# A change to a kernel

A Trainium2 kernel in raw Bass. Each change is traced through the code before it is run; then its result is given, and at the end why.

## The inputs

From the reference program:

~~~python
kernel_name = 'mk_decoder_postln_d2_seqx_r8_5334b3'
~~~

The reference program's inputs, by name, type and shape:

~~~text
x: float32 [16, 128, 256]
ctx_2048: float32 [16, 128, 256]
L0_attn_W: float32 [512, 256]
L0_attn_b: float32 [512]
L0_xattn_ssm_kernel: float32 [16, 256]
L0_xattn_D: float32 [16]
L0_ffn_select_weight: float32 [8, 256, 8]
L0_ffn_select_mean_diff: float32 [8, 256]
L0_ffn_imp_center: float32 [8]
L0_ffn_imp_slope: float32 [8]
L0_ffn_lora_update: float32 [8, 256, 8]
L0_ffn_lora_degen: float32 [8, 256, 8]
L0_ffn_bias_w: float32 [8, 256]
L0_ffn_debias_w: float32 [8, 256]
L1_attn_Wq: float32 [256, 256]
L1_attn_Wk: float32 [64, 256]
L1_attn_Wv: float32 [64, 256]
L1_attn_Wo: float32 [256, 256]
L1_xattn_ln_w: float32 [256]
L1_xattn_ln_b: float32 [256]
L1_xattn_wq: float32 [2048, 256]
L1_xattn_wq_scale: float32 []
L1_xattn_q_in_scale: float32 [256]
L1_xattn_wqx: float32 [2048, 256]
L1_xattn_wqx_scale: float32 []
L1_xattn_qx_in_scale: float32 [256]
L1_xattn_wk: float32 [1024, 256]
L1_xattn_wk_scale: float32 []
L1_xattn_k_in_scale: float32 [256]
L1_xattn_wv: float32 [1024, 256]
L1_xattn_wv_scale: float32 []
L1_xattn_v_in_scale: float32 [256]
L1_xattn_w_kv_x: float32 [2048, 256]
L1_xattn_qln_w: float32 [128]
L1_xattn_qln_b: float32 [128]
L1_xattn_kln_w: float32 [128]
L1_xattn_kln_b: float32 [128]
L1_xattn_qxln_w: float32 [128]
L1_xattn_qxln_b: float32 [128]
L1_xattn_kxln_w: float32 [128]
L1_xattn_kxln_b: float32 [128]
L1_xattn_wproj: float32 [256, 4096]
L1_xattn_proj_w_scale: float32 []
L1_xattn_proj_in_scale: float32 []
L1_xattn_proj_smooth: float32 [4096]
L1_ffn_w_gate: float32 [256, 8]
L1_ffn_w1: float32 [8, 256, 512]
L1_ffn_w3: float32 [8, 256, 512]
L1_ffn_w2: float32 [8, 512, 256]
~~~

## The kernel

This version passes the check below. Parts that the changes do not touch are left out, as marked.

~~~python
import numpy as np
import concourse.bass as bass
from concourse import mybir
from contextlib import ExitStack
F32, F32R, BF16 = mybir.dt.float32, mybir.dt.float32r, mybir.dt.bfloat16
I32, U16 = mybir.dt.int32, mybir.dt.uint16
ACT = mybir.ActivationFunctionType
ALU = mybir.AluOpType
AX = mybir.AxisListType
B, S, C = 16, 128, 256
P = 128
CB = C // P
TOK = B * S
W512 = 512
NTG = TOK // W512
LN_EPS = 1e-5
WARM_UP = 8
CH, CD = 16, 8
NE0, NS0 = 8, 8
SEL, UPD = NE0 * NS0, NE0 * NS0
FW = SEL + UPD + NE0
HQ, HKV, HD = 16, 4, 16
G, D = 8, 128
UW = 4 * D
# ... lines 25 to 29 left out
E, I = 8, 512
IB = I // P
SOFTCAP = 30.0
PIECE = 2
UP_PIECES = 2 * E // PIECE
ROWS = 32
WARM_UNITS, WARM_PRODUCTS, WARM_AT_END, BY_PE = 4, 7, 10, (0, 2, 3, 7)
# ... lines 37 to 46 left out
class Links:
    def __init__(self, eng, sem):
        self.eng, self.sem, self.base, self.n, self.i, self.per = eng, sem, 0, 0, None, 0
# ... lines 50 to 54 left out
    def __call__(self, ins):
        ins.then_inc(self.sem, 1)
# ... lines 57 to 62 left out
        self.b, self.g, self.n, self.peeled, self.b_par, self.turn = b, g, b * per + g, peeled, b_par, turn
    def before(self, k):
        return not self.peeled or self.n >= k
def skewed(eng, outer, per, stages, peel=1):
    def step(b, g, i=None, j=0):
        for stage, lag in stages:
            at, back = (g - lag) % per, -((g - lag) // per)
            if i is not None:
                stage(Unit(i * peel + (j - back), at, per, False, (j - back) % 2, i + (j - back) // 2))
            elif 0 <= b - back < outer:
                stage(Unit(b - back, at, per, True, (b - back) % 2, (b - back) // 2))
    loops = outer // peel - 1
    for b in range(peel):
        for g in range(per):
            step(b, g)
    if loops:
        with eng.Fori(1, loops + 1) as i:
            for j in range(peel):
                for g in range(per):
                    step(None, g, i, j)
    for b in range(peel * (loops + 1), outer):
        for g in range(per):
            step(b, g)
    for g in range(max(lag for _, lag in stages)):
        step(outer + g // per, g % per)
def build(nc, io, stop=99):
    ctx = ExitStack()
    with ctx:
        held = []
        def sem(name):
            held.append(nc.alloc_semaphore(name=name))
            return held[-1]
        def layer(f, *a, **k):
            f(*a, **k, **args)
            nc.clear_and_free_semaphores(list(held))
            held.clear()
            nc.all_engine_barrier()
        def sbuf(c, name, shape, dt):
            return c.enter_context(nc.sbuf_tensor(name, shape, dt))
        X = sbuf(ctx, "X", [P, B, C], F32)
        XT = sbuf(ctx, "XT", [P, CB, TOK], F32)
        small = sbuf(ctx, "small", [P, NSMALL], F32)
        ident = sbuf(ctx, "ident", [P, P], F32)
        row_stats = sbuf(ctx, "row_stats", [P, B, 6], F32)
        ps = [ctx.enter_context(nc.psum_tensor(f"ps{i}", [P, W512], F32)) for i in range(8)]
        def col(name, k=0):
            a = SMALL[name][0] + k
            return small[:, a:a + 1]
# ... lines 111 to 116 left out
        args = dict(nc=nc, io=io, sem=sem, sbuf=sbuf, X=X, XT=XT, small=small, ident=ident, ps=ps,
                    col=col, cols=cols)
        with ExitStack() as conv_ctx:
            ct = sbuf(conv_ctx, "ct", [P, CB, TOK], F32)
            d_ct = nc.alloc_semaphore(name="context_loaded")
            layer(scan_layer, ct, d_ct)
            layer(norm_layer, "n0", from_channels=True)
            layer(conv_layer, ct, d_ct)
        layer(norm_layer, "n1", from_channels=True)
        if stop > 2:
            layer(routed_layer)
        with ExitStack() as quant_ctx:
            quant = Quant(quant_ctx, sbuf) if stop > 3 else None
            with ExitStack() as causal_ctx:
                causal = CausalWeights(causal_ctx, sbuf, nc) if stop > 3 else None
                if stop > 2:
# ... lines 133 to 140 stand in the diff
        if stop > 5:
            experts = Experts(ctx, sbuf, nc, rows_stored)
            layer(gate_layer, experts)
            layer(moe_layer, experts)
            return
        out_done = sem("out_done")
        with nc.Block() as block:
# ... lines 148 to 151 left out
def norm_layer(tag, nc, io, sem, sbuf, X, XT, small, ident, ps, col, cols, from_channels=False,
               back=True, dst=None, eps=LN_EPS, affine=None, through=None, stats=None, early=None):
    dst = X if dst is None else dst
    ctx = ExitStack()
    HB = B // 2
    with ctx:
        st = stats if stats is not None else sbuf(ctx, tag + "_st", [P, B, 6], F32)
        total, diff, var, rstd, shift, power = (sbuf(ctx, f"{tag}_m{k}", [P, B], F32) for k in range(6))
# ... lines 160 to 175 left out
        with nc.Block() as block:
            if through:
                @block.sync
                def _(sp):
                    halves = [slice(half * HB, half * HB + HB) for half in range(2)]
                    for half, h in enumerate(halves):
                        sp.dma_start(X[:, h, :], through[0][half * HB * P:(half + 1) * HB * P, :].rearrange(
                            "(b p) c -> p b c", p=P)).then_inc(d_in[half], 16)
                    for half, h in enumerate(halves):
# ... lines 185 to 193 left out
            def _(pe):
                if from_channels:
                    for b in range(B):
                        for k in range(CB):
                            mm = pe.transpose(tile(b)[:, k * P:(k + 1) * P], XT[:, k, b * S:(b + 1) * S], ident[:, :])
                        if b % 2:
                            mm.then_inc(s_tok, 1)
                if back and not from_channels:
# ... lines 202 to 217 left out
            def _(act):
                if early is not None:
                    early.pack(act)
                def evacuate(tg):
                    for k in range(CB):
                        act.wait_ge(s_back, tg * 2 + k + 1)
                        out, bank = XT[:, k, tg * W512:(tg + 1) * W512], ps[tg * 2 + k][:, :]
                        if affine:
                            ins = act.activation(out, bank, ACT.Identity, bias=col(affine[1], k), scale=col(affine[0], k))
                        else:
                            ins = act.activation(out, bank, ACT.Copy)
                        ins.then_inc(s_free, 1)
                for half in range(2):
                    act.wait_ge(s_shift, half + 1)
                    for b in range(half * HB + BY_DVE, half * HB + HB):
                        act.activation(dst[:, b, :], tile(b), ACT.Identity, bias=shift[:, b:b + 1],
                                       scale=rstd[:, b:b + 1]).then_inc(s_norma, 1)
# ... lines 235 to 241 left out
            def _(pool):
                pool.memset(power[:, :], -0.5).then_inc(s_cst, 1)
                pool.wait_ge(s_cst, 1)
                for half in range(2):
                    h = slice(half * HB, half * HB + HB)
                    pool.wait_ge(s_var, half + 1)
                    pool.tensor_tensor(rstd[:, h], var[:, h], power[:, h], ALU.pow).then_inc(s_rstd, 1)
# ... lines 249 to 251 left out
            def _(dve):
                link = Links(dve, s_link)
                def statistics(half):
                    if through:
                        dve.wait_ge(d_in[half], 16)
                    if stats is None:
                        for b in range(half * HB, half * HB + HB):
                            if from_channels and b % 2 == 0:
                                dve.wait_ge(s_tok, b // 2 + 1)
                            ins = dve.bn_stats(st[:, b, :], tile(b))
# ... lines 262 to 284 left out
def scan_layer(ct, d_ct, nc, io, sem, sbuf, X, XT, small, ident, ps, col, cols):
    ctx = ExitStack()
    with ctx:
# ... lines 288 to 295 left out
        with nc.Block() as block:
# ... lines 297 to 318 left out
            def _(act):
                for tg in range(NTG):
                    if tg >= 2:
                        act.wait_ge(s_scan, 2 * (tg - 1))
                    for m in range(4):
                        act.wait_ge(s_mm, 4 * tg + m + 1)
                        out = (gate if m < CB else val)[:, tg % 2, m % CB, :]
                        act.activation(out, ps[(tg % 2) * 4 + m][:, :], ACT.Sigmoid if m < CB else ACT.Tanh,
                                       bias=col("ab", m)).then_inc(s_act, 1)
            @block.gpsimd
            def _(pool):
                pool.memset(ident[:, :], 0.0).then_inc(s_id, 1)
# ... lines 331 to 352 left out
def conv_layer(ct, d_c, nc, io, sem, sbuf, X, XT, small, ident, ps, col, cols):
    ctx = ExitStack()
    with ctx:
# ... lines 356 to 364 left out
        s_sum, s_mean, s_shift, s_fold = (sem("b_" + n) for n in ("sum", "mean", "shift", "fold"))
# ... lines 366 to 369 left out
        def head(u):
            return u.b * 4 + u.g // 2
        with nc.Block() as block:
# ... lines 373 to 385 left out
            def _(pool):
# ... lines 387 to 391 left out
                def products(u):
# ... lines 393 to 395 left out
                    for k in range(CB):
                        c = ct_v[:, k, half:half + HB, bass.ds(head(u) * CD, CD)]
                        ins = pool.tensor_tensor(kv[:, u.g % 2, k, :].rearrange("p (b j i) -> p b j i", j=CD, i=CD),
                                                 c.unsqueeze(3).to_broadcast([P, HB, CD, CD]),
                                                 c.unsqueeze(2).to_broadcast([P, HB, CD, CD]), ALU.mult)
                    ins.then_inc(s_kv, 1)
                skewed(pool, CH // 4, 8, [(products, 0)])
            @block.tensor
            def _(pe):
                def conv(u):
                    pe.wait_ge(s_kv, u.n + 1)
                    if u.g % 2 == 0:
                        pe.wait_ge(s_tz, head(u) + 1)
# ... lines 409 to 416 left out
            def _(dve):
# ... lines 418 to 424 left out
                def queries(u):
# ... lines 426 to 441 left out
                dve.tensor_tensor(XT[:, :, :], XT[:, :, :], res[:, :, :], ALU.add).then_inc(s_add, 1)
                dve.wait_ge(s_add, 1)
def routed_layer(nc, io, sem, sbuf, X, XT, small, ident, ps, col, cols):
    ctx = ExitStack()
    with ctx:
# ... lines 447 to 449 left out
        pr = sbuf(ctx, "pr", [P, CB, FW], F32)
# ... lines 451 to 468 left out
        s_one, s_pr, s_cm, s_cst, s_mm, s_u, s_z, s_ex, s_mk, s_t, s_te, s_o, s_x, s_link = (
            sem("c_" + n) for n in ("one", "pr", "cm", "cst", "mm", "u", "z", "ex", "mk", "t", "te", "o", "x", "link"))
        def over(a, n):
            return a.unsqueeze(2).to_broadcast([P, B, n])
        with nc.Block() as block:
# ... lines 474 to 484 left out
            def _(pool):
                pool.memset(ones[:, :], 1.0)
                for n in range(NE0):
                    ins = pool.memset(prio[:, n:n + 1], float(NE0 - n))
                ins.then_inc(s_one, 1)
# ... lines 490 to 519 left out
            def _(act):
                for b in range(B):
                    ins = act.activation(sq[:, b, :], X[:, b, :], ACT.Square, accum_out=xx[:, b:b + 1])
                ins.then_inc(s_sq, 1)
                act.wait_ge(s_z, 1)
                act.activation(gt[:, :, :], sc[:, :, :], ACT.Exp, scale=-1.0).then_inc(s_ex, 1)
                for q in range(B // 4):
                    act.wait_ge(s_t, q + 1)
                    act.activation(mkt[:, 4 * q:4 * q + 4, :],
                                   ps[q][0:UPD + NE0, :].rearrange("p (b s) -> p b s", b=4), ACT.Copy).then_inc(s_te, 1)
            @block.vector
            def _(dve):
# ... lines 532 to 540 left out
                dve.tensor_tensor(pr[:, :, SEL + UPD:FW], m, m, ALU.mult).then_inc(s_pr, 1)
# ... lines 542 to 545 left out
                for q in range(B // 2):
# ... lines 547 to 550 left out
                    ins = dve.tensor_copy(xm[:, 2 * q:2 * q + 2, :], bank[:, :, SEL + UPD:FW])
# ... lines 552 to 577 left out
                for h in range(2):
                    bs = slice(h * 8, h * 8 + 8)
                    ins = dve.tensor_tensor(mk[:, bs, 0:UPD].rearrange("p b (n s) -> p b n s", s=NS0),
                                            u_[:, bs, SEL:SEL + UPD].rearrange("p b (n s) -> p b n s", s=NS0),
                                            mk[:, bs, UPD:UPD + NE0].unsqueeze(3).to_broadcast([P, 8, NE0, NS0]), ALU.mult)
                ins.then_inc(s_mk, 1)
# ... lines 584 to 589 left out
class CausalWeights:
    def __init__(self, ctx, sbuf, nc):
        self.wq = sbuf(ctx, "d_wq", [P, CB, C], F32)
        self.wk = sbuf(ctx, "d_wk", [P, CB, P], F32)
        self.wv = sbuf(ctx, "d_wv", [P, CB, HKV * HD], F32)
        self.wo = sbuf(ctx, "d_wo", [P, 2, C], F32)
        self.wide_q = sbuf(ctx, "wide_q", [P, CB, HQ // HKV * P], F32)
        self.wide_k = sbuf(ctx, "wide_k", [P, CB, P], F32)
        self.identb = sbuf(ctx, "identb", [P, P], BF16)
        self.mask = sbuf(ctx, "mask", [P, HQ // HKV, P], BF16)
# ... lines 600 to 602 left out
        self.LOADS = 16 * (3 + HKV)
    def load(self, sp, io):
        for name, dst in (("d_wq", self.wide_q), ("d_wk", self.wide_k), ("d_wv", self.wv)):
            sp.dma_start(dst[:, :, :], io[name].rearrange("(k p) n -> p k n", p=P)).then_inc(self.loaded, 16)
        for h in range(HKV):
            sp.dma_start(self.wo[h * 32:(h + 1) * 32, :, :],
                         io["d_wo"][h * 64:(h + 1) * 64, :].rearrange("(t r) n -> r t n", r=32)).then_inc(self.loaded, 16)
    def pack(self, act):
        act.wait_ge(self.loaded, self.LOADS)
        for k in range(CB):
            for r in range(2):
                wide = self.wide_q[:, k, :].rearrange("p (t r h s) -> p r t h s", t=2, r=2, h=HKV)[:, r, :, :, 0:HD]
                act.activation(self.wq[:, k, :].rearrange("p (t h r d) -> p r t h d", t=2, h=HKV, r=2)[:, r, :, :, :],
                               wide, ACT.Copy).then_inc(self.packed, 1)
        for r in range(2):
            act.activation(self.wk[:, :, :].rearrange("p k (h r d) -> p r k h d", h=HKV, r=2)[:, r, :, :, :],
                           self.wide_k[:, :, :].rearrange("p k (h s) -> p k h s", h=HKV)[:, :, :, 0:HD],
                           ACT.Copy).then_inc(self.packed, 1)
    def fill(self, pool):
# ... lines 622 to 625 left out
        pool.affine_select(out=self.mask[:, :, :], in_=self.mask[:, :, :], compare_op=ALU.is_ge, fill=-1e30,
                           base=0, pattern=[[0, HQ // HKV], [-1, P]], channel_multiplier=1).then_inc(self.filled, 1)
# ... lines 628 to 631 left out
        self.b, self.n, self.par = b, b, b % 2
def causal_layer(held_weights, row_stats, quant, nc, io, sem, sbuf, X, XT, small, ident, ps, col, cols):
    ctx = ExitStack()
    with ctx:
        QB = HQ // HKV
        ROWS = P // HKV
        own = held_weights
        identb, mask, v = own.identb, own.mask, own.v
        side = sbuf(ctx, "side", [P, 2, HKV], F32)
# ... lines 641 to 643 left out
        neg = sbuf(ctx, "neg", [P, 2, HKV, QB], F32)
        pr = sbuf(ctx, "d_pr", [P, 2, HKV, QB, P], F32)
        tot = sbuf(ctx, "d_tot", [P, 2, HKV, QB], F32)
        rec = sbuf(ctx, "rec", [P, 2, HKV, QB], F32)
        pt = sbuf(ctx, "pt_", [P, HKV, 2, 2, P], F32)
        cxt = sbuf(ctx, "cxt", [P, 2, 2, P], F32)
        weights = Weights("sw_", quant, 0, io, sem, sbuf, ctx)
# ... lines 651 to 657 stand in the diff
        def head(u, h):
            return HKV * u.b + h + 1
        def batches(stages):
            for step in range(B + max(lag for _, lag in stages)):
                for stage, lag in stages:
                    if 0 <= step - lag < B:
                        stage(Batch(step - lag))
        with nc.Block() as block:
# ... lines 666 to 670 left out
            def _(pool):
                def normalise(h):
                    def stage(u):
                        pool.wait_ge(s_rc, head(u, h))
                        pool.tensor_tensor(pr[:, u.par, h, :, :], pr[:, u.par, h, :, :],
                                           rec[:, u.par, h, :].unsqueeze(2).to_broadcast([P, QB, P]), ALU.mult
                                           ).then_inc(s_pn, 1)
                    return stage
                def low(u):
                    i = u.b - 4
                    if 0 <= i < PIECES:
# ... lines 682 to 688 stand in the diff
                pe.wait_ge(own.packed, 6)
                pe.wait_ge(own.filled, 2)
                def project(u):
                    x = XT[:, :, u.b * S:(u.b + 1) * S]
                    if u.b >= 1:
                        pe.wait_ge(s_q, u.b)
                        pe.wait_ge(s_k, u.b)
# ... lines 696 to 702 left out
                    for k in range(CB):
                        mm = pe.matmul(bP[:, VALUES:VALUES + HKV * HD], x[:, k, :], own.wv[:, k, :],
                                       start=(k == 0), stop=(k == CB - 1))
                    mm.then_inc(s_mm, 1)
                def masks(heads):
                    def stage(u):
                        for h in heads:
                            if u.b >= 1:
                                pe.wait_ge(s_ex, HKV * (u.b - 1) + h + 1)
                            pe.matmul(bS[h][:, :], identb[:, :], mask[:, :, :].rearrange("p t k -> p (t k)"),
                                      start=True, stop=False)
                    return stage
                def scores(u):
                    pe.wait_ge(s_q, u.b + 1)
                    pe.wait_ge(s_k, u.b + 1)
                    for t in range(2):
                        for h in range(HKV):
                            mm = pe.matmul(bS[h][:, t * C:(t + 1) * C], qt[rows(h), u.par, t, :],
                                           kd[rows(h), u.par, :, :].rearrange("p r k -> p (r k)"), start=False, stop=(t == 1))
                    mm.then_inc(s_s, 1)
# ... lines 723 to 737 stand in the diff
                        for h in range(HKV):
                            mm = pe.matmul(bF[rows(h), 0:C], v[:, u.b % 3, :, :].rearrange("p r n -> p (r n)")[
                                :, r * P + h * ROWS:r * P + (h + 1) * ROWS], pt[:, h, :, r, :], start=(r == 0), stop=(r == 1))
                    mm.then_inc(s_c, 1)
                def out(u):
                    pe.wait_ge(s_cc, u.b + 1)
# ... lines 744 to 751 stand in the diff
                def values(u):
                    act.wait_ge(s_mm, u.b + 1)
                    act.wait_ge(s_q, u.b + 1)
                    if u.b >= 3:
                        act.wait_ge(s_c, u.b - 2)
                    act.activation(v[:, u.b % 3, :, 0:P].rearrange("p r (h s) -> p r h s", h=HKV)[:, :, :, 0:HD],
                                   bP[:, VALUES:VALUES + HKV * HD].rearrange("p (h d) -> p h d", h=HKV).unsqueeze(1)
                                   .to_broadcast([P, 2, HKV, HD]), ACT.Copy).then_inc(s_v, 1)
                def exps(u):
# ... lines 761 to 767 stand in the diff
                        ins.then_inc(s_ex, 1)
                def high(u):
                    i = u.b - 4
                    if 0 <= i < PIECES:
# ... lines 772 to 778 stand in the diff
                                  ).then_inc(s_side, 1)
                dve.wait_ge(s_side, 1)
                dve.tensor_reduce(side1[:, :], side[:, :, :], AX.X, ALU.add).then_inc(s_side, 1)
                quant.constants(dve, col, cols)
                dve.wait_ge(s_side, 2)
                def queries(u):
                    if u.b >= 2:
                        dve.wait_ge(s_s, u.b - 1)
                    dve.tensor_scalar(qt[:, u.par, :, :].rearrange("p t s -> p (t s)"), bP[:, 0:C], float(HD) ** -0.5, None,
                                      ALU.mult).then_inc(s_q, 1)
                def keys(u):
# ... lines 790 to 794 left out
                def maximum(h):
                    def stage(u):
                        dve.wait_ge(s_s, u.b + 1)
                        dve.tensor_reduce(neg[:, u.par, h, :], bS[h][:, :].rearrange("p (t k) -> p t k", t=QB),
                                          AX.X, ALU.max, negate=True).then_inc(s_mx, 1)
                    return stage
                def reciprocal(h):
                    def stage(u):
                        dve.wait_ge(s_ex, head(u, h))
                        if u.b >= 2:
                            dve.wait_ge(s_pn, HKV * (u.b - 2) + h + 1)
                        dve.reciprocal(rec[:, u.par, h, :], tot[:, u.par, h, :]).then_inc(s_rc, 1)
# ... lines 807 to 817 stand in the diff
                        dve.wait_ge(s_o, u.b - 1)
                    dve.tensor_copy(cxt[:, u.par, :, :].rearrange("p t s -> p (t s)"), bF[:, 0:C]).then_inc(s_cc, 1)
                def residual(u):
                    dve.wait_ge(s_o, u.b + 1)
# ... lines 822 to 831 stand in the diff
    total = sbuf(ctx, "head_sums", [P, 2, PIECES, 4], F32)
    for w in range(2 * PAIRS):
        cross, p = divmod(w, PAIRS)
        act.dma_start(st[:, w, :, :], io["wcross" if cross else "wself"][2 * p:2 * p + 2, :, :].rearrange(
            "g (k p) n -> p (g k) n", p=P)).then_inc(d_raw[w], 16)
    for j, (si, sw) in enumerate((("sq", "wsq"), ("sk", "wsk"), ("sv", "wsv"), ("sqx", "wsqx"))):
        act.activation(fold[:, j, :], cols(si), ACT.Copy, scale=col(sw)).then_inc(s_fold, 1)
    act.wait_ge(s_fold, 4)
    heads = [(i, h) for i in range(PIECES) for h in range(4 if i < CB else 2)]
    for w in range(2 * PAIRS):
        cross = w // PAIRS
        act.wait_ge(d_raw[w], 16)
        for i, h in heads:
            x = st[:, w, i, h * D:(h + 1) * D]
            j = 1 if i >= CB else 3 if cross else 0
            scale = 1.0 if cross and i >= CB else fold[:, j, i % CB:i % CB + 1]
            act.activation(x, x, ACT.Copy, scale=scale, accum_out=total[:, w % 2, i, h:h + 1]).then_inc(s_sum, 1)
        for i in range(CB, PIECES):
            if not cross:
                x = st[:, w, i, 2 * D:UW]
                act.activation(x, x, ACT.Copy, scale=fold[:, 2, i % CB:i % CB + 1]).then_inc(s_shift, 1)
        act.wait_ge(s_sum, len(heads) * (w + 1))
        act.activation(total[:, w % 2, 0:CB, :], total[:, w % 2, 0:CB, :], ACT.Copy, scale=-1.0 / D).then_inc(s_mean, 1)
        act.activation(total[:, w % 2, CB:PIECES, 0:2], total[:, w % 2, CB:PIECES, 0:2], ACT.Copy, scale=-1.0 / D
                       ).then_inc(s_mean, 1)
        act.wait_ge(s_mean, 2 * w + 2)
# ... lines 858 to 863 left out
class Weights:
    def __init__(self, tag, quant, first, io, sem, sbuf, ctx):
        self.quant, self.first, self.io = quant, first, io
# ... lines 867 to 870 left out
    def count(self, w, i, pieces=PIECES):
        return (w - self.first) * pieces + i + 1
# ... lines 873 to 876 left out
    def load(self, sp, w):
        if w > self.first:
            sp.wait_ge(self.s_lo, self.count(w - 1, PIECES - 1))
        sp.dma_start(self.st[:, :, :], self.io["centred"][w, :, :, :]).then_inc(self.d_w, 16)
    def load_rows(self, sp, w):
        if w > self.first:
# ... lines 883 to 886 left out
    def high(self, act, w, i):
        act.wait_ge(self.d_w, 16 * (w - self.first) + 16)
        act.activation(self.quant.whi[:, w % 2, i // CB, i % CB, :], self.raw(w, i), ACT.Copy).then_inc(self.s_hi, 1)
    def low(self, pool, w, i):
        pool.wait_ge(self.s_hi, self.count(w, i))
        pool.tensor_tensor(self.quant.wlo[:, w % 2, i // CB, i % CB, :], self.raw(w, i),
                           self.quant.whi[:, w % 2, i // CB, i % CB, :].bitcast(F32), ALU.subtract).then_inc(self.s_lo, 1)
    def rows_high(self, act, w, i):
        act.wait_ge(self.d_p, 16 * (w - self.first) + 16)
        act.activation(self.quant.phi[:, w % 2, i, :, :], self.raw_rows(w, i), ACT.Copy).then_inc(self.s_phi, 1)
    def rows_low(self, pool, w, i):
        pool.wait_ge(self.s_phi, self.count(w, i, 2))
        pool.tensor_tensor(self.quant.plo[:, w % 2, i, :, :], self.raw_rows(w, i),
                           self.quant.phi[:, w % 2, i, :, :].bitcast(F32), ALU.subtract).then_inc(self.s_plo, 1)
class Quant:
# ... lines 902 to 910 left out
    def constants(self, dve, col, cols):
        for j, si in enumerate(("sq", "sk", "sv", "sqx")):
            dve.reciprocal(self.inv[:, j, :], cols(si))
        dve.reciprocal(self.invsm[:, :], cols("smooth"))
        dve.tensor_scalar(self.pscale[:, :], col("pin"), col("pw"), None, ALU.mult)
        for h, names in enumerate((("qw", "qb", "kw", "kb"), ("qxw", "qxb", "kxw", "kxb"))):
            for j, name in enumerate(names):
                k = (float(D) ** -0.5 if j < 2 else 1.0) * (1.0 if j % 2 else float(D) ** 0.5)
                ins = dve.tensor_scalar(self.aff[:, h, j:j + 1], col(name), k, None, ALU.mult)
        return ins
def quant_layer(row_stats, quant, rows_stored, nc, io, sem, sbuf, **args):
    args = dict(nc=nc, io=io, sem=sem, sbuf=sbuf, **args)
    XT, cols, col = args["XT"], args["cols"], args["col"]
# ... lines 924 to 932 stand in the diff
def round_codes(ctx, xq, quant, nc, io, sem, sbuf, X, XT, small, ident, ps, col, cols):
    N = 4 * CB
    TILES = TOK // W512
    BY_ACT = TILES // 2
    HALF = TOK // 2
    y = sbuf(ctx, "y0", [P, 3, TOK], BF16)
    p2 = sbuf(ctx, "p20", [P, 2, TOK], BF16)
# ... lines 940 to 942 left out
    s_y, s_clamp, s_power, s_magic, s_signs, s_z, s_acted, s_copied = (
        sem("e_" + n) for n in ("y", "clamp", "power", "magic", "signs", "z", "acted", "copied"))
# ... lines 945 to 948 left out
    with nc.Block() as block:
# ... lines 950 to 972 left out
        def _(act):
            def scaled(n):
                if n >= 3:
                    act.wait_ge(s_z, (n - 2) * TILES)
                act.activation(y[:, n % 3, :], XT[:, n % CB, :], ACT.Copy,
                               scale=quant.inv[:, n // CB, n % CB:n % CB + 1]).then_inc(s_y, 1)
            scaled(0)
            scaled(1)
            for n in range(N):
                if n + 2 < N:
                    scaled(n + 2)
                for q in range(BY_ACT):
                    act.wait_ge(s_z, n * TILES + q + 1)
                    act.activation(code(n, q), bank(n, q), ACT.Copy).then_inc(s_acted, 1)
            act.wait_ge(s_acted, N * BY_ACT)
        @block.vector
        def _(dve):
            halves = [slice(h * HALF, (h + 1) * HALF) for h in range(2)]
            def round_up(n):
# ... lines 992 to 994 left out
                for i, h in enumerate(halves):
                    dve.wait_ge(s_clamp, 2 * n + i + 1)
                    dve.tensor_scalar(p2[:, n % 2, h].bitcast(U16), y[:, n % 3, h].bitcast(U16), 0x7F80, None,
                                      ALU.bitwise_and).then_inc(s_power, 1)
                if n >= 2:
                    dve.wait_ge(s_z, (n - 1) * TILES)
                for i, h in enumerate(halves):
                    dve.wait_ge(s_power, 2 * n + i + 1)
# ... lines 1003 to 1018 left out
        self.slot, self.par, self.place = self.w % 2, n % 2, n % 4
# ... lines 1020 to 1022 left out
    for step in range(units + max(lag for _, lag in stages)):
        for stage, lag in stages:
            if 0 <= step - lag < units:
                stage(Pair(step - lag))
def attention(xq, row_stats, quant, rows_stored, nc, io, sem, sbuf, X, XT, small, ident, ps, col, cols):
    ctx = ExitStack()
    QW = 2 * D
    HEADS = 4
# ... lines 1031 to 1036 left out
    with ctx:
# ... lines 1038 to 1047 left out
        pt = spare[:, 6 * UW:8 * UW].rearrange("p (i n) -> p i n", i=2)
        qkt = sbuf(ctx, "qkt", [P, 2, HEADS + 2, S], F32)
        neg = sbuf(ctx, "neg_", [P, 2, HEADS], F32)
        pr = sbuf(ctx, "pr_", [P, 2, HEADS, S], F32)
# ... lines 1052 to 1057 left out
        mean_var = sbuf(ctx, "row_mean_var", [P, B, 2], F32)
        spread = sbuf(ctx, "row_spread", [P, B], F32)
        scale = sbuf(ctx, "row_scale", [P, B], F32)
        s_row, s_mean, s_spread, s_scale, s_normed = (sem("u_" + n) for n in ("row", "mean", "spread", "scale", "normed"))
# ... lines 1062 to 1064 left out
        (s_cst, s_chi, s_clo, s_q, s_kv, s_stat, s_var, s_rstd, s_qn, s_kvn, s_tq, s_tk, s_qt, s_kt, s_sc, s_neg,
         s_ex, s_rec, s_pn, s_tp, s_pt, s_o, s_y, s_yc, s_p2, s_m, s_t, s_z, s_w, s_x) = (sem(f"u_{n}") for n in names)
# ... lines 1067 to 1069 left out
        def context(u, after):
# ... lines 1071 to 1075 left out
        with nc.Block() as block:
            @block.sync
            def _(sp):
# ... lines 1079 to 1082 left out
                def load_context(u):
# ... lines 1084 to 1088 left out
                    sp.dma_start(raw[:, b % 4, :, :], io["ctxT"].rearrange("(k p) n -> p k n", p=P)[
                        :, :, b * S:(b + 1) * S]).then_inc(d_c[b % 4], 16)
                def store_rows(u):
                    if not u.last:
                        return
                    sp.wait_ge(s_normed, u.b + 1)
                    for name in ("rows_x", "sums"):
                        sp.dma_start(io[name][u.b * S:(u.b + 1) * S, :], X[:, u.b, :]).then_inc(rows_stored, 16)
                in_steps([(load_weights, 0), (load_context, 0), (store_rows, 7)])
            @block.tensor
            def _(pe):
                pe.wait_ge(s_cst, 3)
                def queries(u):
# ... lines 1102 to 1145 left out
                def scores(u):
# ... lines 1147 to 1154 left out
                def turn_p(u):
# ... lines 1156 to 1160 left out
                    mm.then_inc(s_tp, 1)
                def values(u):
# ... lines 1163 to 1191 left out
            def _(act):
                def context_high(u):
# ... lines 1194 to 1198 left out
                    act.activation(columns(CHI, b), raw[:, b % 4, :, :], ACT.Copy).then_inc(s_chi, 1)
# ... lines 1200 to 1210 left out
                def turned_q(u):
# ... lines 1212 to 1215 left out
                    act.activation(qkt[:, u.par, 0:HEADS, :], bTQ[:, :].rearrange("p (h s) -> p h s", h=HEADS),
                                   ACT.Identity, bias=a[:, 1:2], scale=a[:, 0:1]).then_inc(s_qt, 1)
                def turned_k(u):
# ... lines 1219 to 1222 left out
                    act.activation(qkt[:, u.par, HEADS:HEADS + 2, :], bTK[:, 0:2 * S].rearrange("p (h s) -> p h s", h=2),
                                   ACT.Identity, bias=a[:, 3:4], scale=a[:, 2:3]).then_inc(s_kt, 1)
                def exps(u):
# ... lines 1226 to 1228 left out
                    for h in range(HEADS):
                        ins = act.activation(pr[:, u.par, h, :], bS[:, h * S:(h + 1) * S], ACT.Exp,
# ... lines 1231 to 1237 left out
                def scaled(u):
# ... lines 1239 to 1241 left out
                    for h in range(HEADS):
                        head = HEADS * u.w + h
                        ins = act.activation(y[:, u.par, h * S:(h + 1) * S], bO[:, h * S:(h + 1) * S], ACT.Copy,
                                             scale=invsm[:, head:head + 1])
# ... lines 1246 to 1248 left out
            def _(pool):
# ... lines 1250 to 1280 left out
                def normalise(u):
                    pool.wait_ge(s_rec, u.n + 1)
                    pool.tensor_tensor(pr[:, u.par, :, :], pr[:, u.par, :, :],
                                       rec[:, u.par, :].unsqueeze(2).to_broadcast([P, HEADS, S]), ALU.mult).then_inc(s_pn, 1)
# ... lines 1285 to 1299 left out
            def _(dve):
# ... lines 1301 to 1338 left out
                def power(u):
# ... lines 1340 to 1357 left out
                def row_moments(u):
                    if u.last:
                        dve.wait_ge(s_row, u.b + 1)
                        dve.bn_aggr(mean_var[:, u.b, :], row_stats[:, u.b, :]).then_inc(s_mean, 1)
                def row_normed(u):
                    if u.last:
                        dve.wait_ge(s_scale, u.b + 1)
                        dve.tensor_scalar(X[:, u.b, :], X[:, u.b, :], mean_var[:, u.b, 0:1], scale[:, u.b:u.b + 1],
                                          ALU.subtract, ALU.mult).then_inc(s_normed, 1)
# ... lines 1367 to 1372 left out
        self.low = sbuf(ctx, "w_low", [P, 2, E, 2 * I], F32R)
        self.high = sbuf(ctx, "w_high", [P, 2, E, 2 * I], F32R)
# ... lines 1375 to 1452 left out
def moe_layer(experts, nc, io, sem, sbuf, X, XT, small, ident, ps, col, cols):
    ctx = ExitStack()
    NT = moe_tiles()
    low, high, w2 = experts.low, experts.high, experts.w2
# ... lines 1457 to 1459 left out
    with ctx:
# ... lines 1461 to 1463 left out
        for n, inner in ((B, E),) * 7 + ((E, B), (1, E * B), (1, P), (1, P), (NT + 1, E), (1, P)) + ((CHUNK, NT),) * 2 + (
                (CHUNK, 2 * NT),) * 2:
# ... lines 1466 to 1469 left out
        at_tile, values = buf[13:15], buf[15:17]
# ... lines 1471 to 1487 left out
        row = sbuf(ctx, "f_row", [P, 2, B], F32)
# ... lines 1489 to 1505 left out
        stats = sbuf(ctx, "f_stats", [P, B, 6], F32)
        mean_var = sbuf(ctx, "f_mean_var", [P, B, 2], F32)
        fall, spread_, power, rstd, shift = (sbuf(ctx, "f_" + n, [P, B], F32) for n in ("fall", "spread", "power", "rstd", "shift"))
        s_stats, s_mean, s_fall, s_rstd, s_shift, s_by_act, s_by_dve = (sem("f_" + n) for n in (
# ... lines 1510 to 1516 left out
        turns = ps[1:5]
# ... lines 1518 to 1522 left out
        def chunks(q):
            i, e = experts.place(q)
            first = BY_PE.index(q) * PIECE * CB
            return [(first + n * CB + k, (i, e.start + n, slice(k * I, (k + 1) * I))) for n in range(PIECE) for k in range(CB)]
        with nc.Block() as block:
# ... lines 1528 to 1544 left out
            def _(pe):
                def subtract(q):
# ... lines 1547 to 1623 left out
            def _(act):
                act.activation(minus[:, :], ident[:, :], ACT.Copy, scale=-1.0).then_inc(s_minus, 1)
                logits = ps[6][:, :].rearrange("p (i j e) -> p j i e", i=4, e=ROWS)[:, :, :, 0:E]
                act.activation(lg[:, :, :].rearrange("p (j i) e -> p j i e", i=4), logits, ACT.Tanh,
                               scale=1.0 / SOFTCAP).then_inc(s_th, 1)
# ... lines 1629 to 1659 left out
                for q in range(QUARTERS):
                    act.wait_ge(s_shift, q + 1)
                    for b in by_act(q):
                        act.activation(X[:, b, :], X[:, b, :], ACT.Identity, bias=shift[:, b:b + 1],
                                       scale=rstd[:, b:b + 1]).then_inc(s_by_act, 1)
                act.wait_ge(s_by_act, sum(len(by_act(q)) for q in range(QUARTERS)))
            @block.gpsimd
            def _(pool):
                pool.iota(token_i[:, :], pattern=[[P, B]], base=-TOK, channel_multiplier=1).then_inc(s_token, 1)
                for n in range(E):
                    ins = pool.memset(prio[:, n:n + 1], float(E - n))
# ... lines 1671 to 1705 left out
            def _(dve):
# ... lines 1707 to 1803 left out
                def moments(q):
# ... lines 1805 to 1808 left out
                    for b in range(4 * q, 4 * q + 4):
                        ins = dve.bn_aggr(mean_var[:, b, :], stats[:, b, :])
# ... lines 1811 to 1822 left out
def _launch_arrays(i):
# ... lines 1824 to 1837 left out
    ctx = a["ctx_2048"].reshape(TOK, C)
# ... lines 1839 to 1847 left out
    QB, PAD = HQ // HKV, P // HKV
# ... lines 1849 to 1878 left out
~~~

## The check

Each version is built for the chip and then run in the instruction-level simulator with its race detector on. The run must end, and the outputs must be finite and agree with the reference within bounds. A version can fail by a data race, a semaphore race, a deadlock, NaN or inf, wrong values, a read of memory that it has not written, or a refusal by the build. The simulator fills memory that was never written with NaN and refuses most reads of bytes that still belong to an earlier tile. The race detector takes semaphore waits and drains, with what follows from them, as order. Queue order serves between TensorE's matmuls and transposes, except in the row-tile case below; on another engine it does not order a compute instruction's write after an earlier compute instruction's read, whatever the distance. It also counts as data races, when nothing orders them, two engines on one PSUM bank and 32-partition quadrant, reads included; two matmuls from different row tiles of one tiling mode into one bank and quadrant; and two Pool instructions in which different Q7 cores both read or both write the same 16 partitions, the cores being counted from each operand's start partition. A wait on an engine's compute instruction covers its earlier compute instructions. Most reads of SBUF or PSUM bytes last written under another tensor's name are refused, padding included.

## Change 1, to the kernel above

~~~diff
--- before.py
+++ after.py
@@ -133,8 +133,6 @@
                     layer(norm_layer, "n2", early=causal)
                 if stop > 3:
                     layer(causal_layer, causal, row_stats, quant)
-            if stop > 3:
-                layer(norm_layer, "n3", back=False, stats=row_stats)
             if stop > 4:
                 rows_stored = nc.alloc_semaphore(name="rows_stored")
                 layer(quant_layer, row_stats, quant, rows_stored)
@@ -651,7 +649,17 @@
         (s_side, s_mm, s_k, s_q, s_v, s_s, s_mx, s_ex, s_rc, s_pn, s_tp, s_cp, s_c, s_cc, s_o,
          s_x) = (sem("d_" + n) for n in ("side", "mm", "k", "q", "v", "s", "mx", "ex", "rc", "pn",
                                          "tp", "cp", "c", "cc", "o", "x"))
+        mean_var = sbuf(ctx, "d_mean_var", [P, B, 2], F32)
+        first, second = (sbuf(ctx, "d_" + n, [P, B], F32) for n in ("first", "second"))
+        power = sbuf(ctx, "d_power", [P, 1], F32)
+        lnx = sbuf(ctx, "d_lnx", [P, 2, C], F32)
+        s_row, s_mean, s_power, s_step, s_first, s_second, s_normed, s_lnx = (sem("d_" + n) for n in (
+            "row", "mean", "power", "step", "first", "second", "normed", "lnx"))
         bP, bS, bT, bF = ps[0], ps[1:5], ps[5:7], ps[7]
+        ROW = HKV
+        turns = [(h, step - lag) for step in range(B + 6) for h, lag in ((2, 3), (3, 3), (ROW, 6), (0, 2), (1, 2))
+                 if 0 <= step - lag < B]
+        turn_no = {turn: i for i, turn in enumerate(turns)}
         KEYS, VALUES = C, C + P
         def rows(h):
             return slice(h * ROWS, (h + 1) * ROWS)
@@ -682,7 +690,23 @@
                         weights.low(pool, 0, i)
                     elif PIECES <= i < PIECES + 2:
                         weights.rows_low(pool, 0, i - PIECES)
-                batches([(low, 1)] + [(normalise(h), 2) for h in range(HKV)])
+                def deviations(u):
+                    pool.wait_ge(s_mean, u.b + 1)
+                    r, q, variance = first[:, u.b:u.b + 1], second[:, u.b:u.b + 1], mean_var[:, u.b, 1:2]
+                    pool.tensor_scalar(r, variance, LN_EPS, None, ALU.add).then_inc(s_step, 1)
+                    pool.wait_ge(s_step, 4 * u.b + 1)
+                    pool.tensor_tensor(r, r, power[:, :], ALU.pow).then_inc(s_first, 1)
+                    pool.wait_ge(s_first, u.b + 1)
+                    pool.tensor_tensor(q, variance, r, ALU.mult).then_inc(s_step, 1)
+                    pool.wait_ge(s_step, 4 * u.b + 2)
+                    pool.tensor_tensor(q, q, r, ALU.mult).then_inc(s_step, 1)
+                    pool.wait_ge(s_step, 4 * u.b + 3)
+                    pool.tensor_scalar(q, q, LN_EPS, None, ALU.add).then_inc(s_step, 1)
+                    pool.wait_ge(s_step, 4 * u.b + 4)
+                    pool.tensor_tensor(q, q, power[:, :], ALU.pow).then_inc(s_second, 1)
+                pool.memset(power[:, :], -0.5).then_inc(s_power, 1)
+                pool.wait_ge(s_power, 1)
+                batches([(deviations, 4), (low, 1)] + [(normalise(h), 2) for h in range(HKV)])
             @block.tensor
             def _(pe):
                 pe.wait_ge(own.loaded, own.LOADS)
@@ -723,15 +747,23 @@
                 def turn(heads):
                     def stage(u):
                         for h in heads:
+                            n = turn_no[h, u.b]
                             pe.wait_ge(s_pn, head(u, h))
-                            if head(u, h) > 2:
-                                pe.wait_ge(s_cp, head(u, h) - 2)
+                            if n >= 2:
+                                pe.wait_ge(s_cp, n - 1)
                             for t in range(QB):
-                                mm = pe.transpose(bT[h % 2][:, t * P:(t + 1) * P], pr[:, u.par, h, t, :], ident[:, :])
+                                mm = pe.transpose(bT[n % 2][:, t * P:(t + 1) * P], pr[:, u.par, h, t, :], ident[:, :])
                             mm.then_inc(s_tp, 1)
                     return stage
+                def turn_row(u):
+                    n = turn_no[ROW, u.b]
+                    pe.wait_ge(s_lnx, u.b + 1)
+                    pe.wait_ge(s_cp, n - 1)
+                    for k in range(CB):
+                        mm = pe.transpose(bT[n % 2][:, k * P:(k + 1) * P], lnx[:, u.par, k * P:(k + 1) * P], ident[:, :])
+                    mm.then_inc(s_tp, 1)
                 def context(u):
-                    pe.wait_ge(s_cp, head(u, HKV - 1))
+                    pe.wait_ge(s_cp, turn_no[HKV - 1, u.b] + 1)
                     if u.b >= 1:
                         pe.wait_ge(s_x, u.b)
                     for r in range(2):
@@ -744,8 +776,8 @@
                     for t in range(2):
                         mm = pe.matmul(bF[:, C:2 * C], cxt[:, u.par, t, :], own.wo[:, t, :], start=(t == 0), stop=(t == 1))
                     mm.then_inc(s_o, 1)
-                batches([(scores, 2), (turn((2, 3)), 3), (project, 0), (context, 3), (turn((0,)), 2), (masks((0,)), 1), (out, 3),
-                         (turn((1,)), 2), (masks((1, 2, 3)), 1)])
+                batches([(scores, 2), (turn((2, 3)), 3), (project, 0), (turn_row, 6), (context, 3), (turn((0,)), 2), (masks((0, 1)), 1), (out, 3),
+                         (masks((2,)), 1), (turn((1,)), 2), (masks((3,)), 1)])
             @block.scalar
             def _(act):
                 act.wait_ge(own.zeroed, 3)
@@ -761,7 +793,7 @@
                     for h in range(HKV):
                         act.wait_ge(s_mx, head(u, h))
                         if u.b >= 2:
-                            act.wait_ge(s_tp, HKV * (u.b - 2) + h + 1)
+                            act.wait_ge(s_tp, turn_no[h, u.b - 2] + 1)
                         for t in range(QB):
                             ins = act.activation(pr[:, u.par, h, t, :], bS[h][:, t * P:(t + 1) * P], ACT.Exp,
                                                  bias=neg[:, u.par, h, t:t + 1], accum_out=tot[:, u.par, h, t:t + 1])
@@ -772,7 +804,13 @@
                         weights.high(act, 0, i)
                     elif PIECES <= i < PIECES + 2:
                         weights.rows_high(act, 0, i - PIECES)
-                batches([(values, 1), (high, 1), (exps, 2)])
+                def rows_scaled(u):
+                    act.wait_ge(s_normed, u.b + 1)
+                    act.wait_ge(s_second, u.b + 1)
+                    if u.b >= 2:
+                        act.wait_ge(s_tp, turn_no[ROW, u.b - 2] + 1)
+                    act.activation(lnx[:, u.par, :], X[:, u.b, :], ACT.Copy, scale=second[:, u.b:u.b + 1]).then_inc(s_lnx, 1)
+                batches([(values, 1), (rows_scaled, 5), (high, 1), (exps, 2)])
             @block.vector
             def _(dve):
                 dve.tensor_reduce(side[:, :, :], ident[:, :].rearrange("p (h r d) -> p r h d", h=HKV, r=2), AX.X, ALU.add
@@ -807,11 +845,26 @@
                     return stage
                 def turned(h):
                     def stage(u):
-                        dve.wait_ge(s_tp, head(u, h))
+                        n = turn_no[h, u.b]
+                        dve.wait_ge(s_tp, n + 1)
                         if u.b >= 1:
                             dve.wait_ge(s_c, u.b)
-                        dve.tensor_copy(pt[:, h, :, :, :].rearrange("p t r s -> p (t r s)"), bT[h % 2][:, :]).then_inc(s_cp, 1)
+                        dve.tensor_copy(pt[:, h, :, :, :].rearrange("p t r s -> p (t r s)"), bT[n % 2][:, :]).then_inc(s_cp, 1)
                     return stage
+                def turned_row(u):
+                    n = turn_no[ROW, u.b]
+                    dve.wait_ge(s_tp, n + 1)
+                    for k in range(CB):
+                        ins = dve.tensor_scalar(XT[:, k, u.b * S:(u.b + 1) * S], bT[n % 2][:, k * P:(k + 1) * P],
+                                                col("lnw", k), col("lnb", k), ALU.mult, ALU.add)
+                    ins.then_inc(s_cp, 1)
+                def row_moments(u):
+                    dve.wait_ge(s_row, u.b + 1)
+                    dve.bn_aggr(mean_var[:, u.b, :], row_stats[:, u.b, :]).then_inc(s_mean, 1)
+                def row_normed(u):
+                    dve.wait_ge(s_first, u.b + 1)
+                    dve.tensor_scalar(X[:, u.b, :], X[:, u.b, :], mean_var[:, u.b, 0:1], first[:, u.b:u.b + 1],
+                                      ALU.subtract, ALU.mult).then_inc(s_normed, 1)
                 def context(u):
                     dve.wait_ge(s_c, u.b + 1)
                     if u.b >= 2:
@@ -822,10 +875,11 @@
                     dve.tensor_tensor(X[:, u.b, :], X[:, u.b, :], bF[:, C:2 * C], ALU.add).then_inc(s_x, 1)
                 def statistics(u):
                     dve.wait_ge(s_x, u.b + 1)
-                    dve.bn_stats(row_stats[:, u.b, :], X[:, u.b, :])
-                batches([(maximum(0), 2), (turned(2), 3), (maximum(1), 2), (turned(3), 3), (maximum(2), 2), (reciprocal(0), 2),
-                         (maximum(3), 2), (keys, 0), (queries, 0), (reciprocal(1), 2), (context, 3), (turned(0), 2), (reciprocal(2), 2),
+                    dve.bn_stats(row_stats[:, u.b, :], X[:, u.b, :]).then_inc(s_row, 1)
+                batches([(row_moments, 4), (maximum(0), 2), (turned(2), 3), (maximum(1), 2), (turned(3), 3), (maximum(2), 2), (reciprocal(0), 2),
+                         (maximum(3), 2), (keys, 0), (queries, 0), (row_normed, 5), (turned_row, 6), (reciprocal(1), 2), (context, 3), (turned(0), 2), (reciprocal(2), 2),
                          (residual, 3), (statistics, 3), (turned(1), 2), (reciprocal(3), 2)])
+                dve.wait_ge(s_cp, len(turns))
 def centre_weights(ctx, act, d_raw, d_centred, s_sum, s_mean, s_shift, s_fold, io, sbuf, col, cols):
     st = sbuf(ctx, "raw_weights", [P, 2 * PAIRS, PIECES, UW], F32)
     fold = sbuf(ctx, "fold", [P, 4, CB], F32)
@@ -924,9 +978,6 @@
     ctx = ExitStack()
     with ctx:
         xq = sbuf(ctx, "xq", [P, 4, CB, TOK], F32R)
-        with ExitStack() as inner:
-            lnx = sbuf(inner, "lnx", [P, B, C], F32)
-            norm_layer("ln", dst=lnx, affine=("lnw", "lnb"), **args)
         with ExitStack() as inner:
             round_codes(inner, xq, quant, **args)
         attention(xq, row_stats, quant, rows_stored, **args)
~~~

### Trace

1. Hunks in order.
   - Main: the `norm_layer, "n3"` call (with `back=False, stats=row_stats`) goes.
   - Causal allocations: `mean_var`, `first`, `second`, `power`, `lnx` (2 x 256 fp32), eight semaphores, `turns` and `turn_no`.
   - Pool: `deviations` at lag 4 and a memset of `power`.
   - PE: `turn` takes its bank by `turn_no`, `turn_row` is added at lag 6, `context` has a new `s_cp` target, and the masks are split.
   - ACT: `exps` waits on a new `s_tp` target, and `rows_scaled` is added at lag 5 between `values` and `high`.
   - DVE: `turned` is renumbered; `turned_row` (writes XT), `row_moments` and `row_normed` (writes X) are added; `statistics` now increments `s_row`; a final `s_cp` wait is added.
   - Quant: the "ln" norm layer goes.

2. Does `turns` number the transposes as PE issues them? The list per step is (2, lag 3), (3, lag 3), (ROW, lag 6), (0, lag 2), (1, lag 2). PE issues `turn((2, 3))`, `turn_row`, `turn((0,))`, `turn((1,))`, which is the same order. DVE runs `turned(2)`, `turned(3)`, `turned_row`, `turned(0)`, `turned(1)`, also the same. Step 2 gives n = 0, 1; steps 3, 4 and 5 give 2 to 13; step 6 gives n = 14, 15, and ROW of batch 0 is 16. The total is 16 x 5 = 80, matched by `dve.wait_ge(s_cp, len(turns))`. Both loops run B + 6 = 22 steps.

3. Bank reuse: for n = 2 PE waits `s_cp >= 1`, so the copy of turn 0 has left bank bT[0]. For n = 16, `pe.wait_ge(s_cp, 15)` covers turn 14, the last user of bT[0]. `context` for batch 0 waits for turn_no[3,0]+1 = 4, which covers heads 0 to 3 (n = 0, 1, 2, 3). The ordering holds.

4. `exps` reuse of `pr`: batch 2 head 0 waits for turn_no[0,0]+1 = 1 and head 3 for 4. Turn (3,0) is n = 3 in PE step 3, before ACT needs it in step 4. No trouble.

5. Masks: at step s, `masks((0, 1))` writes bS[0] and bS[1] for batch s-1 after `s_ex` reaches 4(s-2)+1 and 4(s-2)+2. Those values mean ACT has read the bank, and ACT itself waited on `s_mx`, so the DVE read is over too. The split only moves the waits earlier; it needs DVE maxima that come early in DVE's step. On PE alone this makes no cycle.

6. Pool arithmetic: `deviations(0)` waits for `s_mean` 1, then raises `s_step` to 1, `s_first` to 1, `s_step` to 2, 3 and 4, then `s_second`. Waits 4*0+1 to 4*0+4 match, since batch b adds exactly four. All operands are SBUF, [P,1], with the same start partition, so every core stays on its own partitions. `power` is written by the memset and waited on through `s_power`. `mean_var` comes from DVE `bn_aggr`, whose input was written by `statistics` with `s_row` waited on.

7. `row_moments` at lag 4: step 4 asks `s_row >= 1`, and `statistics(0)` ran in DVE step 3. No obstacle.

8. Now the new ACT stage against its neighbours. ACT's list is `[(values, 1), (rows_scaled, 5), (high, 1), (exps, 2)]`. The first time `rows_scaled` runs is step 5, with batch 0:
   - `values(4)`
   - `rows_scaled(0)`: `act.wait_ge(s_normed, u.b + 1)`, so `s_normed >= 1`
   - `high(4)`
   - `exps(3)`, which raises `s_ex` from 12 to 16, one per head.
   
   ACT runs its stream in order, so no exponent of batch 3 is issued until `s_normed` is 1.

9. Who raises `s_normed`? Only `row_normed`, on DVE at lag 5, also in step 5 for batch 0. DVE step 5 reads: `row_moments(1)`, `maximum(0)` of batch 3, `turned(2)` of batch 2, `maximum(1)`, `turned(3)`, `maximum(2)`, `reciprocal(0)` of batch 3, `maximum(3)`, `keys(5)`, `queries(5)`, `row_normed(0)`. So `reciprocal(0)` of batch 3 precedes `row_normed(0)` in the same queue.

10. What does that reciprocal wait for? `dve.wait_ge(s_ex, head(u, h))` with `return HKV * u.b + h + 1` gives 4*3+0+1 = 13. After ACT step 4, which holds `exps(2)`, `s_ex` is 12. The 13th increment comes from `exps(3)` head 0, behind `rows_scaled(0)` on ACT.

11. Might the lag structure let one side run ahead? `batches` loops over steps and then over stages, calling `stage(Batch(step - lag))`; it is plain unrolled Python with no reordering, and raw Bass keeps the emitted order per engine. DVE cannot pass a wait on its own queue. Neither `s_normed` nor `s_ex` has another writer in the printed code. The cycle closes: ACT waits for `s_normed` 1, DVE must first pass `s_ex` 13, and that needs ACT to go on. It depends on no timing.

12. Do the two waits really get reached? ACT `values(4)` needs `s_mm` 5 and `s_q` 5 (project and queries of batch 4, step 4) and `s_c` 2 (context of batch 1, step 4); these lie before the knot. DVE reaches the reciprocal once scores(3) and turns (2,2) and (3,2) are done, both at the head of PE step 5, with normalise(2) in Pool step 4. So both engines stall there, and PE and Pool follow.

13. Remaining places, briefly. `lnx` reuse from batch 2 on waits on `turn_no[ROW, u.b - 2] + 1`, which is right. `turned_row` writes XT columns of batch b six steps after `project(b)` read them, with `s_mm` passed by DVE through queries. `row_normed` writes X after `s_first`, which follows the statistics read. `turned_row` reads PSUM once per instruction, and its scalars are SBUF columns. Added SBUF is about 2.3 KiB per partition, and the full total cannot be formed from the printed lines; removing the "ln" buffer frees 16 KiB elsewhere. Before step 5 no new race appears: the banks of turns 0 to 13 have the same parity as the head.

14. Weighing: no earlier fault shows in the build or in steps 0 to 4. The ACT/DVE cycle at step 5 is certain on every schedule. The version should stop in the causal layer with ACT held at `s_normed >= 1` and DVE held at `s_ex >= 13`. The forecast is a deadlock.

Verdict before the run: it deadlocks (chance of passing: 3 in 100).

### Result

The version deadlocked.

~~~text
DeadlockException: Deadlock detected!
simulate(): machine quiescent with 17 timeline(s) still parked — deadlock:
  core 0 I-2262: parked on SemWait { wait: SyncWait { sync_type: semaphore, id: 107, ant_name: Some("sw_hi"), wait_mode: sem_ge_imm, wait_value: Some(1), wait_reg: None }, receive_overhead_ns: 35 }
  core 0 I-2787: parked on SemWait { wait: SyncWait { sync_type: semaphore, id: 120, ant_name: Some("d_pn"), wait_mode: sem_ge_imm, wait_value: Some(13), wait_reg: None }, receive_overhead_ns: 12 }
  core 0 I-3745: parked on SemWait { wait: SyncWait { sync_type: semaphore, id: 133, ant_name: Some("d_normed"), wait_mode: sem_ge_imm, wait_value: Some(1), wait_reg: None }, receive_overhead_ns: 4 }
[cut]
~~~

## Trying a fix

Steps 8 to 10 found this fault. The `d_normed` line, value 1, is ACT in `rows_scaled(0)`; `d_pn` 13 is PE at head 0 of batch 3, and `sw_hi` 1 is Pool in `low`, both downstream. DVE's `s_ex` line is cut. ACT must issue `exps` before `rows_scaled`.

~~~diff
--- before.py
+++ after.py
@@ -811,5 +811,5 @@
                         act.wait_ge(s_tp, turn_no[ROW, u.b - 2] + 1)
                     act.activation(lnx[:, u.par, :], X[:, u.b, :], ACT.Copy, scale=second[:, u.b:u.b + 1]).then_inc(s_lnx, 1)
-                batches([(values, 1), (rows_scaled, 5), (high, 1), (exps, 2)])
+                batches([(values, 1), (high, 1), (exps, 2), (rows_scaled, 5)])
             @block.vector
             def _(dve):
~~~

With `exps(3)` first, `s_ex` reaches 13 and DVE arrives at `row_normed(0)`, which frees `rows_scaled(0)`. `turn_row(0)` needs `s_lnx` only in PE step 6, after `project(6)`, so no new cycle shows; later steps repeat the pattern and the drain ends at 80 turns. Counts and space are unchanged. The risk is a race or wrong values after step 5, which the deadlock hid, or a wait in a left-out line. Chance of passing: 87 in 100.

The patched version passed the check.

The run confirms that the new order ends step 5 and every later step within bounds; the patched version was not run on a chip. It cures the fault: no wait is dropped. It gives up `rows_scaled` ahead of the same step's exponents. The cause's "ACT must issue `exps` before `rows_scaled`" is too strong: DVE's `row_normed` placed ahead of `reciprocal(0)` would also open the cycle.

## Why change 1 failed

The deciding rule comes from the code: each stream issues its waits in order, so two waits that each stand ahead of the other's increment can never be met. Before the change, each wait in ACT's `values`, `high` and `exps` was met by work that needed no later ACT stage. The Trainium skill's debugging page lists unsatisfiable semaphore waits as a cause of hangs, so a chip would hang too (not run).

The trace in hindsight. Steps 8 to 11 decided it. The result confirms the ScalarE wait in step 8 and step 12's claim that PE and Pool stall too.

Step 13 has one false reason: "with `s_mm` passed by DVE through queries". The printed `queries` waits only on `s_s` >= u.b - 1 and names no `s_mm`. The lines of `keys` are left out. In the printed lines, `turned_row`'s own wait for `s_tp` >= n + 1 orders the XT write, since `turn_row(b)` follows `project(b)` on PE; `maximum`'s earlier wait for `s_s` >= u.b + 1 does so too. The conclusion stands.

The patched version settles, in the simulator, the doubts about bank turns, masks and Pool arithmetic.

To carry over. When a change adds a stage that makes one engine wait on another in a software-pipelined list, write out one steady step of both queues and check that the producing stage does not stand behind a wait that only the waiting engine's later stages can meet.
